# A change to a kernel

A Trainium2 kernel in raw Bass. Each change is traced through the code before it is run; then its result is given, and at the end why.

## The inputs

The reference program's inputs, by name, type and shape:

~~~text
x: float32 [8, 128, 512]
itok_B_3_7: int32 [8]
itok_Bx16_0_63: int32 [8, 16]
itok_B_207_1644: int32 [8]
L0_cond_A: float32 [8, 512, 16]
L0_cond_B: float32 [8, 16, 512]
L0_attn_weight_qkv: float32 [6144, 512]
L0_attn_weight_proj: float32 [512, 4096]
L0_cond2_Wq: float32 [4096, 512]
L0_cond2_Wk: float32 [1024, 512]
L0_cond2_Wv: float32 [1024, 512]
L0_cond2_Wo: float32 [512, 4096]
L0_cond2_q_norm_w: float32 [128]
L0_cond2_k_norm_w: float32 [128]
L0_cond2_k_cache: float32 [64, 32, 8, 128]
L0_cond2_v_cache: float32 [64, 32, 8, 128]
L0_ffn_W_base: float32 [512, 512]
L0_ffn_b_base: float32 [512]
L0_ffn_W_gate: float32 [8, 512]
L0_ffn_A: float32 [8, 16, 512]
L0_ffn_B: float32 [8, 512, 16]
~~~

## The kernel

This version passes the check below. Parts that the changes do not touch are left out, as marked.

~~~python
from contextlib import ExitStack
import numpy as np
import concourse.bass as bass
from concourse import mybir
F32 = mybir.dt.float32
F32R = mybir.dt.float32r
BF16 = mybir.dt.bfloat16
I32 = mybir.dt.int32
U32 = mybir.dt.uint32
ALU = mybir.AluOpType
ACT = mybir.ActivationFunctionType
AX = mybir.AxisListType
P = 128
N = 8
HID = 512
NC_ = HID // P
R = 16
G = 8
HG = 4
NH = G * HG
PAGE = 32
CACHED = 512
KC = CACHED // P
KEYS = CACHED + P
E = 8
SCALE = float(1.0 / np.sqrt(128.0))
# ... lines 27 to 33 left out
def inverse_frequencies():
    return (np.float32(1.0) / np.power(np.float32(10000.0), np.arange(0, P, 2, dtype=np.float32) / np.float32(P))
            ).astype(np.float32)
def block_program(nc, x, ids_adapter, table_pages, cache_len, lora_a, lora_b, w_qkv, w_proj, wq, wk, wv, wo,
                  q_norm, k_norm, k_cache, v_cache, w_base, b_base, w_gate, ex_a, ex_b, out):
# ... lines 39 to 41 left out
    with ctx:
        def at(name, shape, dt, kb):
            return nc.alloc_sbuf_tensor_at(name, shape, dt, offset=base0 + int(kb * KB))
        def sem(name):
            return ctx.enter_context(nc.semaphore(name))
# ... lines 47 to 51 left out
        xin = at("xin", [P, N, HID], F32, 32)
        folded = at("folded", [P, 5, P], F32, 48)
        fvs_hi = at("fvs_hi", [P, P], F32R, 51)
# ... lines 55 to 72 stand in the diff
        theta = at("theta", [P, N, 64], F32, 98)
        turns = at("turns", [P, N, 64], F32, 100)
        turns2 = at("turns2", [P, N, 64], F32, 102)
        sin_t = at("sin_t", [P, N, 64], F32, 104)
        cos_t = at("cos_t", [P, N, 64], F32, 106)
        maskall = at("maskall", [P, N, CACHED], BF16, 108)
        freqs = at("freqs", [P, 64], F32, 180)
        qn_b = at("qn_b", [P, P], F32, 180.25)
        kn_b = at("kn_b", [P, P], F32, 180.75)
        pages = at("pages", [P, N * 16], I32, 181.25)
        rmax = at("rmax", [P, N * HG], F32, 181.75)
        rden = at("rden", [P, N * HG], F32, 181.875)
        tabs = at("tabs", [P, N, 4, P], F32, 184)
# ... lines 86 to 105 left out
        kraw = at("kraw", [P, 2, KC, P], F32, 188)
        vraw = at("vraw", [P, 2, KC, P], F32, 192)
# ... lines 108 to 115 left out
        ebraw = at("ebraw", [P, E, NC_, R], F32, 160)
        ebj = at("ebj", [P, NC_, E, R], F32, 162)
# ... lines 118 to 127 left out
        hw = at("hw", [P, 2, E, R], F32, 176)
# ... lines 129 to 132 left out
        before = at("before", [P, E, E], F32, 182)
        ident = at("ident", [P, P], F32, 205)
        zl = at("zl", [P, N, R], F32, 205.5)
        SM = 206.0
        blockmask = at("blockmask", [P, N], F32, SM)
        pos = at("pos", [P, N], F32, SM + 0.03125)
        len_i = at("len_i", [P, N], I32, SM + 0.0625)
        len_f = at("len_f", [P, N], F32, SM + 0.09375)
        tok = at("tok", [P, 1], F32, SM + 0.125)
        id_sb = at("id_sb", [1, N], I32, SM + 0.15625)
# ... lines 143 to 150 left out
        idx_a = at("idx_a", [P, N * KC], I32, SM + 0.53125)
        idx_b = at("idx_b", [P, N * KC], I32, SM + 0.65625)
        slot8 = at("slot8", [P, 1], I32, SM + 0.78125)
        kvown = at("kvown", [P, 2, P], F32, SM + 0.8125)
        ps_a = ctx.enter_context(nc.psum_tensor("ps_a", [P, 2 * HID], F32))
        ps_b = ctx.enter_context(nc.psum_tensor("ps_b", [P, 2 * HID], F32))
        ps_t = [ctx.enter_context(nc.psum_tensor(f"ps_t{i}", [P, HID], F32)) for i in range(2)]
        ps_q = ctx.enter_context(nc.psum_tensor("ps_q", [P, HID], F32))
        ps_o = ctx.enter_context(nc.psum_tensor("ps_o", [P, HID], F32))
        ps_s = [ps_a, ps_b]
        HALF = KEYS // 2
        ps_k = ps_b[:, HID + HALF:HID + HALF + P]
        x2_d = nc.dram_tensor("x2_scratch", [N, P, HID], F32, kind="Internal").ap()
# ... lines 164 to 169 stand in the diff
        id_in = sem("id_in")
        lora_in = sem("lora_in")
        small_in = sem("small_in")
        pages_in = sem("pages_in")
        ident_ok = sem("ident_ok")
        bmask_ok = sem("bmask_ok")
# ... lines 176 to 182 stand in the diff
        zT_done = sem("zT_done")
        zl_full = sem("zl_full")
        zl_done = sem("zl_done")
        tb = sem("tb")
        sin_ok = sem("sin_ok")
        tab_out = sem("tab_out")
        idx_ok = sem("idx_ok")
        wq_in = [sem(f"wq_in{i}") for i in range(2)]
        wp_in = [sem(f"wp_in{i}") for i in range(2)]
        w_full = sem("w_full")
        w_done = sem("w_done")
        p_full = sem("p_full")
# ... lines 195 to 206 left out
        fo_hi = sem("fo_hi")
        fo_lo = sem("fo_lo")
        fv_in = [sem(f"fv_in{i}") for i in range(2)]
# ... lines 210 to 224 left out
        kg_in = [sem(f"kg_in{i}") for i in range(2)]
        vg_in = [sem(f"vg_in{i}") for i in range(2)]
# ... lines 227 to 303 left out
        def yt_bank(n):
            return ps_t[(END + n) % 2]
        LATE_DMAS = 3 + E
        TB_ALL = 32
# ... lines 308 to 326 left out
        def s_bank(pos):
            return ps_o if pos % 2 == 0 else ps_q
        def f_bank(h):
            return ps_a[:, (h % 2) * HID:(h % 2 + 1) * HID]
        def o_bank(s):
            return ps_b[:, (s % 2) * HID:(s % 2 + 1) * HID]
        def w_dst(wa, wo_t, wpar, t):
            one = bass.ds(wpar, 1)
# ... lines 335 to 349 left out
        def late_parts(bank, i, lo):
            b = ps_t[bank][:, :].rearrange("p (c m) -> p c m", c=NC_)
# ... lines 352 to 361 left out
        def _(sp):
            sp.dma_start(id_sb[:], ids_adapter.rearrange("(o n) -> o n", o=1)).then_inc(id_in, 16)
            for n in range(0, N, 2):
                sp.dma_start(xin[:, n:n + 2, :], x[n:n + 2].rearrange("n b i -> b n i")).then_inc(x_in[n // 2], 16)
            def load_w(g):
                sp.dma_start(wraw[g % 2][:], w_qkv[g * 6 * P:(g + 1) * 6 * P, :].rearrange("(t p) o -> p t o", p=P)
                             ).then_inc(wq_in[g % 2], 16)
# ... lines 369 to 390 stand in the diff
                sp.dma_start(tab[:, par, :, :].rearrange("p a d -> p (a d)"), tab_d[n]).then_inc(tab_in[par], 16)
                sp.dma_start(mask[:, par, 0:CACHED], mask_d[n]).then_inc(tab_in[par], 16)
            def load_wtile(g, t, slot):
                if t < HG:
                    src = wq[bass.ds(g * QW + t * P, P), :]
                elif t == HG:
                    src = wk[bass.ds(g * P, P), :]
                elif t == HG + 1:
                    src = wv[bass.ds(g * P, P), :]
                else:
# ... lines 401 to 437 stand in the diff
                    load_tables(1, 1)
            for s in range(N):
                sp.wait_ge(out2_done, N * (G - 1) + s + 1)
# ... lines 441 to 459 left out
            for n in range(N):
                step(G - 1, n, True)
                if n == 0:
# ... lines 463 to 470 left out
                    sp.dma_start(bias_b[:], b_base.rearrange("(o i) -> o i", o=1).broadcast_to([P, HID])
# ... lines 472 to 484 left out
        @block.gpsimd
        def _(pool):
            pool.memset(ident[:], 0.0).then_inc(ident_ok, 1)
# ... lines 488 to 493 stand in the diff
            pool.iota(keyidx[:], pattern=[[1, CACHED]], base=0, channel_multiplier=0,
                      allow_small_or_imprecise_dtypes=True).then_inc(iota_ok, 1)
            pool.iota(slot8[:], pattern=[[0, 1]], base=0, channel_multiplier=8).then_inc(iota_ok, 1)
            pool.wait_ge(bmask_ok, 1)
            pool.affine_select(out=blockmask[:], in_=blockmask[:], compare_op=ALU.is_ge, fill=0.0, base=0,
                               pattern=[[-R, N]], channel_multiplier=1).then_inc(bmask_ok, 1)
            pool.wait_ge(bmask_ok, 2)
            pool.affine_select(out=blockmask[:], in_=blockmask[:], compare_op=ALU.is_ge, fill=0.0, base=R - 1,
                               pattern=[[R, N]], channel_multiplier=-1).then_inc(bmask_ok, 1)
            pool.memset(halfs[:], -0.5).then_inc(iota_ok, 1)
            pool.memset(mask[:, :, CACHED:KEYS], 0.0).then_inc(iota_ok, 1)
            pool.wait_ge(pages_in, 16)
            pool.wait_ge(iota_ok, 5)
            for q in range(4):
                rows = slice(PAGE * q, PAGE * q + PAGE)
                pool.tensor_scalar(idx_a[rows, :], pages[rows, :].rearrange("p (m q) -> p m q", q=4)[:, :, q],
                                   float(PAGE * G), float(-PAGE * G * q), ALU.mult, ALU.add).then_inc(idx_ok, 1)
            pool.wait_ge(idx_ok, 4)
            pool.tensor_tensor(idx_a[:], idx_a[:], slot8[:].broadcast_to([P, N * KC]), ALU.add).then_inc(idx_ok, 1)
            pool.wait_ge(idx_ok, 5)
            def gather(rows_d, raw, arrived, idx, n, par):
                for c in range(KC):
                    k = n * KC + c
                    pool.indirect_dma_start(raw[:, par, c, :], None, rows_d,
                                            bass.IndirectOffsetOnAxis(idx[:, k:k + 1].bitcast(U32), 0)
                                            ).then_inc(arrived[par], 16)
            def z_products(g, s):
                if s == 0:
                    pool.wait_ge(prob, 4 * (g + 1))
                    if g == 0:
                        pool.wait_ge(tab_out, 32 * N)
# ... lines 525 to 527 left out
                for tp in range(s // 2 + 1):
                    pr = pairs_p[:, s, tp, :, :].unsqueeze(3).broadcast_to([P, HG, 2, R])
                    zz = zl[:, 2 * tp:2 * tp + 2, :].unsqueeze(1).broadcast_to([P, HG, 2, R])
                    out = z[:, Z_FIRST[s] + tp, :].rearrange("p (h t r) -> p h t r", h=HG, r=R)
                    ins = pool.tensor_tensor(out, pr, zz, ALU.mult)
                ins.then_inc(z_done, 1)
# ... lines 534 to 543 stand in the diff
                                   ).then_inc(st_pool, 1)
                wait_alone(pool, st_pool, J * 3 + 1)
                pool.tensor_tensor(rs[:, par, HG:], ms[:, par, HG:], halfs[:, HG:], ALU.pow).then_inc(rms_k, 1)
                wait_alone(pool, sqq_done, (J + 1) * HG + 1)
                pool.tensor_scalar(ms[:, par, 0:HG], ss[:, par, 0:HG], 1.0 / P, EPS_RMS, ALU.mult, ALU.add
# ... lines 549 to 552 left out
                pool.tensor_scalar(qs[:, par, :], rs[:, par, 0:HG], -SCALE, None, ALU.mult).then_inc(st_done, 1)
            stats(0, 0)
            def step(g, n, last):
# ... lines 556 to 558 left out
                if n == 0 and not last:
                    pool.tensor_scalar(idx_b[:], idx_a[:], 1.0, None, ALU.add).then_inc(ix_ok, 1)
                    wait_alone(pool, ix_ok, g * 2 + 1)
                idx = idx_a if n < N - 2 else idx_b
                if more:
                    wait_alone(pool, t_full, g * PER_G + PRO + sum(len(groups_of(m, last)) for m in range(n)))
                    gather(k_rows, kraw, kg_in, idx, (n + 2) % N, par)
                wait_alone(pool, vg_in[par], (g * 4 + n // 2 + 1) * 64)
                wait_alone(pool, pv_full, J + 1)
                pool.tensor_copy(v_hi[:, 0:KC, :], vraw[:, par, :, :]).then_inc(vc_hi, 1)
                wait_alone(pool, vc_hi, J + 1)
                pool.tensor_tensor(v_lo[:, 0:KC, :], vraw[:, par, :, :], v_hi[:, 0:KC, :].bitcast(F32),
                                   ALU.subtract).then_inc(vc_lo, 1)
                if more:
                    wait_alone(pool, vc_lo, J + 1)
                    gather(v_rows, vraw, vg_in, idx, (n + 2) % N, par)
                if not (last and n == N - 1):
                    stats(J + 1, 1 - par)
                if n == N - 1 and not last:
                    wait_alone(pool, kg_in[1], (g * 4 + 4) * 64)
                    wait_alone(pool, vg_in[1], (g * 4 + 4) * 64)
                    pool.tensor_copy(idx_a[:], idx_b[:]).then_inc(ix_ok, 1)
                    wait_alone(pool, ix_ok, g * 2 + 2)
                    wait_alone(pool, kg_in[1], (g * 4 + 5) * 64)
                    wait_alone(pool, vg_in[1], (g * 4 + 5) * 64)
                    wait_alone(pool, kg_in[0], (g * 4 + 5) * 64)
                    wait_alone(pool, vg_in[0], (g * 4 + 5) * 64)
# ... lines 586 to 600 left out
            for n in range(N):
                pool.wait_ge(x2r_in[n % 2], 16 * (n // 2 + 1))
                pool.tensor_tensor(x2r[:, n % 2, :], x2r[:, n % 2, :], bias_b[:], ALU.add).then_inc(x2b, 1)
        def mm3(pe, o, l_hi, l_lo, r_hi, r_lo, start, stop):
            pe.matmul(o, l_hi, r_lo, start=start, stop=False)
            pe.matmul(o, l_lo, r_hi, start=False, stop=False)
            return pe.matmul(o, l_hi, r_hi, start=False, stop=stop)
        @block.tensor
        def _(pe):
            pe.wait_ge(ident_ok, 2)
# ... lines 611 to 617 stand in the diff
            def ring(i, name, srcs):
                pos = t_pos(i, name)
                if pos >= 2:
                    freed, count = t_freed(*T_RING[pos - 2])
                    pe.wait_ge(freed, count)
                for c, src in enumerate(srcs):
                    mm = pe.transpose(ps_t[pos % 2][:, c * P:(c + 1) * P], src, ident[:])
                return mm
            def w_group(g, t):
# ... lines 627 to 629 left out
                ring(g, f"W{t}", [raw[:, :, j] for j in range(NC_)]).then_inc(w_full, 1)
            def p_group(g, h):
                if h == 0:
                    pe.wait_ge(wp_in[g % 2], 16 * (g // 2 + 1))
                ring(g, f"P{h}", [wpraw[g % 2][:, ot, h * P:(h + 1) * P] for ot in range(NC_)]).then_inc(p_full, 1)
# ... lines 635 to 642 left out
            def fold(g, t):
# ... lines 644 to 648 left out
                for j in range(NC_):
                    mm = pe.matmul(ps_a[:, t * P:(t + 1) * P], wT[:, t, j, :], aall[:, :, j, :],
                                   start=(j == 0), stop=(j == NC_ - 1))
                if t == 5:
                    mm.then_inc(fold_full, 1)
            def mix_product(g):
# ... lines 655 to 658 left out
                for h in range(HG):
                    mm = pe.matmul(o[:, h * P:(h + 1) * P], folded[:, h, :], folded[:, 4, :], start=True, stop=True)
                mm.then_inc(mix_full, 1)
            def scores_s(g, s):
# ... lines 663 to 668 left out
                o = s_bank(9 * g + 1 + s)[:, 0:HG * R * (s + 1)]
                pe.matmul(o.rearrange("p (h m) -> p h m", h=HG), zlT[:, s, :], mix[:, :, 0:R * (s + 1)],
                          start=True, stop=True).then_inc(y_full, 1)
            def fold_out(g, h):
# ... lines 673 to 677 left out
                mm3(pe, f_bank(h), fvs_hi[:, :], fvs_lo[:, :], wpT_hi[:, h, :], wpT_lo[:, h, :], True, True
                    ).then_inc(fo_full, 1)
            def z_out(i, s):
# ... lines 681 to 694 stand in the diff
                if s >= 2:
                    pe.wait_ge(x2t_lo, s - 1)
# ... lines 697 to 708 stand in the diff
                    mm = pe.matmul(ps_a[:, h * HID:(h + 1) * HID], bselT[:, c, :],
                                   xT[:, c, 4 * h:4 * h + 4, :].rearrange("p n b -> p (n b)"),
                                   start=(c == 0), stop=(c == NC_ - 1))
                mm.then_inc(zT_full, 1)
            w_group(0, 0)
            w_group(0, 1)
            pe.wait_ge(zT_done, 2)
            for n in range(N):
# ... lines 717 to 722 stand in the diff
            w_group(0, 3)
            fold(0, 2)
            w_group(0, 4)
# ... lines 726 to 790 left out
            def transposed(idx, bank, outs_ins):
                pe.wait_ge(t_lo, idx + 1)
                for o, i in outs_ins:
                    mm = pe.transpose(ps_t[bank][:, o * P:(o + 1) * P], i, ident[:])
                return mm.then_inc(t_full, 1)
# ... lines 796 to 798 left out
            def k_group(idx, bank, g, n):
                pe.wait_ge(kg_in[n % 2], (g * 4 + n // 2 + 1) * 64)
                transposed(idx, bank, [(c, kraw[:, n % 2, c, :]) for c in range(KC)])
            def project_q(n, wpar, cs):
                for c in cs:
                    wh, wl = (w[:, bass.ds(wpar, 1), c, 0:QW].rearrange("p a m -> p (a m)") for w in (wa_hi, wa_lo))
                    mm = mm3(pe, ps_q[:, :], x2T_hi[:, c, n, :], x2T_lo[:, c, n, :], wh, wl, c == 0, c == NC_ - 1)
                if cs[-1] == NC_ - 1:
                    mm.then_inc(aq_full, 1)
            def w0_tail(t):
                transposed(t, t % 2, [(c, wpraw[0][:, t, c * P:(c + 1) * P]) for c in range(NC_)])
            def project_kv(n, wpar):
                for c in range(NC_):
                    wh, wl = (w[:, bass.ds(wpar, 1), c, QW:PW].rearrange("p a m -> p (a m)") for w in (wa_hi, wa_lo))
                    mm = mm3(pe, ps_o[:, 0:2 * P], x2T_hi[:, c, n, :], x2T_lo[:, c, n, :], wh, wl,
                             c == 0, c == NC_ - 1)
                mm.then_inc(akv_full, 1)
# ... lines 816 to 858 left out
            def values(cs, own_group, last_head_group):
                for c in cs:
# ... lines 861 to 864 left out
                    mm = mm3(pe, ps_o[:, :], v_hi[:, c, :], v_lo[:, c, :], pT_hi[:, c, :], pT_lo[:, c, :],
                             c == 0, c == KC)
                if cs[-1] == KC:
                    mm.then_inc(pv_full, 1)
            def out_proj(wpar, heads):
                for h in heads:
                    wh, wl = (w[:, bass.ds(wpar, 1), h, :].rearrange("p a m -> p (a m)") for w in (wo_hi, wo_lo))
                    mm = mm3(pe, ps_o[:, :], oT_hi[:, h, :], oT_lo[:, h, :], wh, wl, h == 0, h == HG - 1)
                if heads[-1] == HG - 1:
                    mm.then_inc(f_full, 1)
            own_k(0)
            def late_group(i, bank, t):
# ... lines 877 to 882 left out
                elif t == 5:
                    pe.wait_ge(t_lo, i + 1)
                    for c in range(NC_):
                        mm = pe.transpose(ps_t[bank][:, c * P:c * P + E], gateraw[:, c * P:(c + 1) * P],
                                          ident[0:E, 0:E])
                    mm.then_inc(t_full, 1)
# ... lines 889 to 891 left out
            def step(g, n, first, last):
# ... lines 893 to 905 left out
                def scores(h, halves=(0, 1)):
                    s, q = ps_s[h % 2], slice(h * P, (h + 1) * P)
                    if 0 in halves:
                        pe.wait_ge(s_read, J * 4 + h + 1)
                        mm3(pe, s[:, 0:HALF], qT_hi[:, q], qT_lo[:, q], kT_hi[:, par, 0:HALF],
                            kT_lo[:, par, 0:HALF], True, True)
                    if 1 in halves:
                        if h == 0:
                            pe.wait_ge(kt_lo, J + 1)
                        mm3(pe, s[:, HID:HID + HALF], qT_hi[:, q], qT_lo[:, q], kT_hi[:, par, HALF:KEYS],
# ... lines 916 to 977 left out
            def y_transposes(n):
# ... lines 979 to 983 left out
                for c in range(NC_):
                    mm = pe.transpose(yt_bank(n)[:, c * P:(c + 1) * P], y[:, n, c * P:(c + 1) * P], ident[:])
                mm.then_inc(yt_full, 1)
            def gate(n):
# ... lines 988 to 990 left out
                for c in range(NC_):
                    mm = mm3(pe, ps_b[:, (n % 2) * HID:(n % 2) * HID + P + E], yT_hi[:, n % 2, c, :],
                             yT_lo[:, n % 2, c, :], gaT_hi[:, c, :], gaT_lo[:, c, :], c == 0, c == NC_ - 1)
                mm.then_inc(g_full, 1)
            def base(n):
                if n >= 2:
                    pe.wait_ge(fin_done, n - 1)
                for c in range(NC_):
                    mm = mm3(pe, ps_a[:, (n % 2) * HID:(n % 2 + 1) * HID], yT_hi[:, n % 2, c, :],
                             yT_lo[:, n % 2, c, :], wbT_hi[:, c, :], wbT_lo[:, c, :], c == 0, False)
                mm.then_inc(base_full, 1)
            def hw_transpose(n):
# ... lines 1003 to 1005 left out
                pe.transpose(ps_q[:, 0:P], hw[:, n % 2, :, :].rearrange("p e r -> p (e r)"), ident[:]
# ... lines 1007 to 1025 left out
                hw_transpose(n - 1)
                base(n)
                experts(n - 1)
            hw_transpose(N - 1)
# ... lines 1030 to 1038 stand in the diff
            def w_copy(g, t):
                act.wait_ge(w_full, 6 * g + t + 1)
                act.activation(wT[:, t, :, :], ring(g, f"W{t}")[:, :].rearrange("p (c b) -> p c b", c=NC_), ACT.Copy
                               ).then_inc(w_done, 1)
            def p_copy(g, h):
                act.wait_ge(p_full, HG * g + h + 1)
                act.activation(wpT_hi[:, h, :], ring(g, f"P{h}")[:, :], ACT.Copy).then_inc(p_hi, 1)
            def z_copy(i, j):
                act.wait_ge(zt_full, 5 * (i - 1) + j + 1)
                if i == 1 and j == 0:
                    act.wait_ge(sin_ok, 2)
                    act.wait_ge(tb, TB_ALL)
                act.activation(zT_hi[:, 4 * j:4 * j + 4, :].rearrange("p k m -> p (k m)"), ring(i, f"Z{j}")[:, :],
                               ACT.Copy).then_inc(zt_hi, 1)
            def c_copy(t):
                act.wait_ge(w0_full, t + 1)
                act.activation(w_dst(wa_hi, wo_hi, 0, t),
                               ring(G, f"C{t}")[:, :].rearrange("p (c m) -> p c m", c=NC_), ACT.Copy).then_inc(w0_hi, 1)
            def fold_copy(g):
                act.wait_ge(fold_full, g + 1)
                act.activation(folded[:, :, :].rearrange("p a m -> p (a m)"), ps_a[:, 0:5 * P], ACT.Copy
                               ).then_inc(fold_done, 1)
                act.activation(fvs_hi[:, :], ps_a[:, 5 * P:6 * P], ACT.Copy).then_inc(fvs_hi_ok, 1)
            def mix_copy(g):
                act.wait_ge(mix_full, g + 1)
                act.activation(mix[:, :, :].rearrange("p h m -> p (h m)"), s_bank(9 * g)[:, :], ACT.Copy
                               ).then_inc(mix_done, 1)
# ... lines 1066 to 1073 stand in the diff
                act.activation(sc, sc, ACT.Exp, scale=SCALE).then_inc(exp2, 1)
            def x2_hi(s):
                act.wait_ge(x2t_full, s + 1)
                act.activation(x2T_hi[:, :, s, :], f_bank(s).rearrange("p (c b) -> p c b", c=NC_), ACT.Copy
                               ).then_inc(x2t_hi, 1)
            act.wait_ge(tb, TB_ANGLES)
# ... lines 1080 to 1123 left out
            def copy_hi(idx, bank, dst, width=HID):
                act.wait_ge(t_full, idx + 1)
                src = ps_t[bank][:, 0:width]
                if len(dst.shape) == 3:
                    src = src.rearrange("p (c m) -> p c m", c=dst.shape[1])
                act.activation(dst, src, ACT.Copy).then_inc(t_hi, 1)
            def copy_kv(J):
                act.wait_ge(akv_full, J + 1)
                act.activation(kvown[:, :, :].rearrange("p a d -> p (a d)"), ps_o[:, 0:2 * P], ACT.Copy
# ... lines 1133 to 1137 left out
            def own_k_hi(J, par):
                act.wait_ge(kt_full, J + 1)
                act.activation(kT_hi[:, par, CACHED:KEYS], ps_k, ACT.Copy).then_inc(kt_hi, 1)
            def squares_q(J, par, heads=range(HG)):
                for h in heads:
# ... lines 1143 to 1145 left out
                    act.activation(squares[:], ps_q[:, h * P:(h + 1) * P], ACT.Square, accum_out=ss[:, par, h:h + 1]
# ... lines 1147 to 1164 left out
            def output_hi(count):
                act.wait_ge(pv_full, count + 1)
                act.activation(oT_hi[:, :, :].rearrange("p h m -> p (h m)"), ps_o[:, :], ACT.Copy).then_inc(o_hi, 1)
            def late_copy(idx, bank, i):
# ... lines 1169 to 1171 left out
                else:
                    dst = ebT[:, :].rearrange("p (o j) -> p j o", j=NC_)
                    src = ps_t[bank][:, :].rearrange("p (j o) -> p j o", j=NC_)
                act.activation(dst, src, ACT.Copy).then_inc(t_hi, 1)
            def step(g, n, first, last):
# ... lines 1177 to 1193 left out
                def own_v_hi():
                    act.wait_ge(kv_copied, J + 1)
                    act.wait_ge(pv_full, J + 1)
                    act.activation(v_hi[:, KC, :], kvown[:, 1, :], ACT.Copy).then_inc(vs_hi, 1)
                def normalise(h):
                    act.wait_ge(r_done, J * 4 + h + 1)
                    act.activation(sm[:, h, :], sm[:, h, :], ACT.Copy, scale=rd[:, h:h + 1]).then_inc(p_act, 1)
# ... lines 1201 to 1240 left out
            def y_copy(n):
# ... lines 1242 to 1245 left out
                act.activation(yT_hi[:, n % 2, :, :].rearrange("p c m -> p (c m)"), yt_bank(n)[:, :], ACT.Copy
# ... lines 1247 to 1251 left out
            def hw_copy(n):
                act.wait_ge(ht_full, n + 1)
                act.activation(hwT[:, n % 2, :], ps_q[:, 0:P], ACT.Copy).then_inc(ht_done, 1)
# ... lines 1255 to 1260 left out
                    y_copy(n + 1)
                if n >= 1:
                    hw_copy(n - 1)
# ... lines 1264 to 1275 stand in the diff
                c1 = 6.28125
                c2 = float(2 * np.pi - c1)
                magic = 1.5 * 2.0 ** 23
                dve.tensor_copy(len_f[:], len_i[:]).then_inc(tb, 1)
                dve.wait_ge(tb, 1)
                dve.tensor_scalar(pos[:], len_f[:], tok[:, 0:1], None, ALU.add).then_inc(tb, 1)
                dve.wait_ge(tb, 2)
                dve.tensor_tensor(theta[:], pos[:].unsqueeze(2).broadcast_to([P, N, 64]),
                                  freqs[:].unsqueeze(1).broadcast_to([P, N, 64]), ALU.mult).then_inc(tb, 1)
                dve.wait_ge(tb, 3)
                i = 3
                for dst, quarter in ((sin_t, 0.0), (cos_t, 0.25)):
                    dve.tensor_scalar(turns[:], theta[:], float(1 / (2 * np.pi)), quarter, ALU.mult, ALU.add
                                      ).then_inc(tb, 1)
                    dve.wait_ge(tb, i + 1)
                    dve.tensor_scalar(turns2[:], turns[:], magic, None, ALU.add).then_inc(tb, 1)
                    dve.wait_ge(tb, i + 2)
                    dve.tensor_scalar(turns[:], turns2[:], -magic, None, ALU.add).then_inc(tb, 1)
                    dve.wait_ge(tb, i + 3)
                    dve.scalar_tensor_tensor(out=turns2[:], in0=turns[:], scalar=-c1, in1=theta[:],
                                             op0=ALU.mult, op1=ALU.add).then_inc(tb, 1)
                    dve.wait_ge(tb, i + 4)
                    dve.scalar_tensor_tensor(out=dst[:], in0=turns[:], scalar=-c2, in1=turns2[:],
                                             op0=ALU.mult, op1=ALU.add).then_inc(tb, 1)
                    dve.wait_ge(tb, i + 5)
                    i += 5
                dve.tensor_scalar(cos_t[:], cos_t[:], float(np.pi / 2), None, ALU.add).then_inc(tb, 1)
                dve.wait_ge(tb, i + 1)
                for dst in (sin_t, cos_t):
                    dve.tensor_scalar(dst[:], dst[:], 3.1415925, -3.1415925, ALU.min, ALU.max).then_inc(tb, 1)
                assert i + 3 == TB_ANGLES
            def tables():
                dve.wait_ge(sin_ok, 2)
                for which, w in ((0, qn_b), (2, kn_b)):
                    for half in range(2):
                        wh = w[:, 64 * half:64 * half + 64].unsqueeze(1).broadcast_to([P, N, 64])
                        dve.tensor_tensor(tabs[:, :, which, 64 * half:64 * half + 64], cos_t[:], wh, ALU.mult
                                          ).then_inc(tb, 1)
                    dve.scalar_tensor_tensor(out=tabs[:, :, which + 1, 0:64], in0=sin_t[:], scalar=-1.0,
                                             in1=w[:, 64:128].unsqueeze(1).broadcast_to([P, N, 64]),
                                             op0=ALU.mult, op1=ALU.mult).then_inc(tb, 1)
                    dve.tensor_tensor(tabs[:, :, which + 1, 64:128], sin_t[:],
                                      w[:, 0:64].unsqueeze(1).broadcast_to([P, N, 64]), ALU.mult).then_inc(tb, 1)
                for n in range(N):
                    dve.tensor_scalar(maskall[:, n, :], keyidx[:], len_f[:, n:n + 1], MASKED, ALU.is_ge, ALU.mult
# ... lines 1321 to 1326 stand in the diff
                dve.wait_ge(zT_full, h + 1)
                dve.tensor_tensor(zlT[:, 4 * h:4 * h + 4, :],
                                  ps_a[:, h * HID:(h + 1) * HID].rearrange("p (n b) -> p n b", n=4),
                                  blockmask[:, 4 * h:4 * h + 4].unsqueeze(2).broadcast_to([P, 4, P]), ALU.mult
# ... lines 1331 to 1336 left out
            def ring(i, name):
                return ps_t[t_pos(i, name) % 2]
            def products_s(g, s):
                w = R * (s + 1)
# ... lines 1341 to 1344 left out
                zz = zl[:, 0:s + 1, :].rearrange("p n r -> p (n r)").unsqueeze(1).broadcast_to([P, HG, w])
                dve.tensor_tensor(prod[:, s % 2, :, 0:w], src, zz, ALU.mult).then_inc(y_done, 1)
            def sums_s(g, s):
# ... lines 1348 to 1350 left out
                dve.tensor_reduce(score[:, s, :, 0:s + 1],
                                  prod[:, s % 2, :, 0:R * (s + 1)].rearrange("p h (t r) -> p h t r", r=R),
                                  AX.X, ALU.add).then_inc(y_red, 1)
            def soft_rows():
                return soft[:, :, :, :].rearrange("p s h t -> p (s h) t")
            def soft_max(g):
# ... lines 1357 to 1362 left out
                dve.tensor_tensor(soft_rows(), sc, rmax[:, :].unsqueeze(2).broadcast_to([P, N * HG, N]), ALU.subtract
                                  ).then_inc(smx, 1)
            def soft_sum(g):
                dve.wait_ge(exp2, g + 1)
                dve.tensor_reduce(rden[:, :], soft_rows(), AX.X, ALU.add).then_inc(smx, 1)
# ... lines 1368 to 1372 left out
                rr = rden[:, :].rearrange("p (s h) -> p s h", h=HG).unsqueeze(3).broadcast_to([P, N, HG, 2])
                for tp in range(N // 2):
                    dve.tensor_tensor(pairs_p[:, :, tp, :, :], soft[:, :, :, 2 * tp:2 * tp + 2], rr, ALU.mult
                                      ).then_inc(prob, 1)
            def p_low(g, h):
                dve.wait_ge(p_hi, HG * g + h + 1)
                dve.tensor_tensor(wpT_lo[:, h, :], ring(g, f"P{h}")[:, :], wpT_hi[:, h, :].bitcast(F32), ALU.subtract
                                  ).then_inc(p_lo, 1)
            def z_low(i, j):
                dve.wait_ge(zt_hi, 5 * (i - 1) + j + 1)
                hi = zT_hi[:, 4 * j:4 * j + 4, :].rearrange("p k m -> p (k m)")
                dve.tensor_tensor(zT_lo[:, 4 * j:4 * j + 4, :].rearrange("p k m -> p (k m)"), ring(i, f"Z{j}")[:, :],
                                  hi.bitcast(F32), ALU.subtract).then_inc(zt_lo, 1)
            def c_low(t):
                dve.wait_ge(w0_hi, t + 1)
                dve.tensor_tensor(w_dst(wa_lo, wo_lo, 0, t),
                                  ring(G, f"C{t}")[:, :].rearrange("p (c m) -> p c m", c=NC_),
                                  w_dst(wa_hi, wo_hi, 0, t).bitcast(F32), ALU.subtract).then_inc(w0_lo, 1)
            def fold_low(g):
                dve.wait_ge(fvs_hi_ok, g + 1)
                dve.tensor_tensor(fvs_lo[:, :], ps_a[:, 5 * P:6 * P], fvs_hi[:, :].bitcast(F32), ALU.subtract
                                  ).then_inc(fvs_ok, 1)
# ... lines 1395 to 1402 stand in the diff
                dve.wait_ge(out2_full, N * g + s + 1)
                if g >= 1:
                    dve.wait_ge(out2_done, N * (g - 1) + s + 1)
                dve.tensor_tensor(xin[:, s, :], o_bank(s), xin[:, s, :], ALU.add).then_inc(out2_done, 1)
            def x2_low(s):
                dve.wait_ge(x2t_hi, s + 1)
                dve.tensor_tensor(x2T_lo[:, :, s, :], f_bank(s).rearrange("p (c b) -> p c b", c=NC_),
                                  x2T_hi[:, :, s, :].bitcast(F32), ALU.subtract).then_inc(x2t_lo, 1)
# ... lines 1411 to 1495 left out
            def copy_lo(idx, bank, hi, lo, width=HID):
                dve.wait_ge(t_hi, idx + 1)
                src = ps_t[bank][:, 0:width]
                if len(hi.shape) == 3:
                    src = src.rearrange("p (c m) -> p c m", c=hi.shape[1])
                dve.tensor_tensor(lo, src, hi.bitcast(F32), ALU.subtract).then_inc(t_lo, 1)
            def rope_q_parts(J, par):
                q = ps_q[:, :].rearrange("p (h d) -> p h d", h=HG)
                dve.wait_ge(aq_full, J + 1)
                dve.wait_ge(tab_in[par], tab_count(J, par))
                ta = tab[:, par, 0, :].unsqueeze(1).broadcast_to([P, HG, P])
                dve.tensor_tensor(rope_a[:, 0:HG, :], q, ta, ALU.mult).then_inc(ro_ab, 1)
                rope_q_half(par, 0)
            def rope_q_half(par, half):
                q = ps_q[:, :].rearrange("p (h d) -> p h d", h=HG)
                a, b = 64 * half, 64 * (1 - half)
                dve.tensor_tensor(rope_b[:, 0:HG, a:a + 64], q[:, :, b:b + 64],
                                  tab[:, par, 1, a:a + 64].unsqueeze(1).broadcast_to([P, HG, 64]), ALU.mult
                                  ).then_inc(ro_ab, 1)
            def rope_q(J):
                dve.wait_ge(ro_ab, (J + 1) * 3)
                dve.tensor_tensor(rope_a[:, 0:HG, :], rope_a[:, 0:HG, :], rope_b[:, 0:HG, :], ALU.add
                                  ).then_inc(rq_done, 1)
            def own_k_lo(J, par):
                dve.wait_ge(kt_hi, J + 1)
                dve.tensor_tensor(kT_lo[:, par, CACHED:KEYS], ps_k, kT_hi[:, par, CACHED:KEYS].bitcast(F32),
                                  ALU.subtract).then_inc(kt_lo, 1)
            def rope_k(J, par):
# ... lines 1524 to 1526 left out
                dve.scalar_tensor_tensor(out=rope_a[:, HG, :], in0=k, scalar=r, in1=tab[:, par, 2, :],
                                         op0=ALU.mult, op1=ALU.mult).then_inc(rk_ab, 1)
                for half in range(2):
                    a, b = 64 * half, 64 * (1 - half)
                    dve.scalar_tensor_tensor(out=rope_b[:, HG, a:a + 64], in0=k[:, b:b + 64], scalar=r,
                                             in1=tab[:, par, 3, a:a + 64], op0=ALU.mult, op1=ALU.mult
                                             ).then_inc(rk_ab, 1)
                dve.wait_ge(rk_ab, (J + 1) * 3)
                dve.tensor_tensor(rope_a[:, HG, :], rope_a[:, HG, :], rope_b[:, HG, :], ALU.add).then_inc(rk_done, 1)
# ... lines 1536 to 1564 left out
            def output_lo(count):
                dve.wait_ge(o_hi, count)
                dve.tensor_tensor(oT_lo[:, :, :].rearrange("p h m -> p (h m)"), ps_o[:, :],
                                  oT_hi[:, :, :].rearrange("p h m -> p (h m)").bitcast(F32), ALU.subtract
                                  ).then_inc(o_lo, 1)
            def add_output(count, m, new=False):
# ... lines 1571 to 1576 left out
                else:
                    dve.tensor_tensor(y[:, m, :], ps_o[:, :], y[:, m, :], ALU.add).then_inc(f_done, 1)
            def step(g, n, first, last):
# ... lines 1580 to 1585 left out
                def group(name):
                    i, bank = t_index(n, name, last)
                    if name[0] == "L":
# ... lines 1589 to 1591 left out
                        else:
                            lo, src = late_parts(bank, int(name[1:]), 1)
                            hi, _ = late_parts(bank, int(name[1:]), 0)
                            dve.tensor_tensor(lo, src, hi.bitcast(F32), ALU.subtract).then_inc(t_lo, 1)
# ... lines 1596 to 1599 left out
                def least(h):
# ... lines 1601 to 1605 left out
                    dve.tensor_tensor_reduce(out=sm[:, h, :].rearrange("p (b k) -> p b k", b=2), in0=halves,
                                             in1=mask[:, par, :].rearrange("p (b k) -> p b k", b=2),
                                             scale=qs[:, par, h:h + 1], scalar=3.0e38, op0=ALU.add, op1=ALU.min,
# ... lines 1609 to 1612 left out
                def normalise(h):
                    reciprocal(h)
                    dve.wait_ge(r_done, J * 4 + h + 1)
                    dve.tensor_scalar(sm[:, h, :], sm[:, h, :], rd[:, h:h + 1], None, ALU.mult).then_inc(p_dve, 1)
# ... lines 1617 to 1629 left out
                dve.tensor_tensor(v_lo[:, KC, :], kvown[:, 1, :], v_hi[:, KC, :].bitcast(F32), ALU.subtract
# ... lines 1631 to 1671 left out
            def route(n):
# ... lines 1673 to 1714 left out
                dve.scalar_tensor_tensor(out=hw[:, i, :, :], in0=g_ps[:, 0:P].rearrange("p (e r) -> p e r", r=R),
                                         scalar=inv, in1=wgt.unsqueeze(2).broadcast_to([P, E, R]),
                                         op0=ALU.mult, op1=ALU.mult).then_inc(hw_done, 1)
            def finish(n):
# ... lines 1719 to 1722 left out
                dve.tensor_tensor(fin[:, n % 2, :], ps_a[:, (n % 2) * HID:(n % 2 + 1) * HID], x2r[:, n % 2, :],
                                  ALU.add).then_inc(fin_done, 1)
# ... lines 1725 to 1750 left out
    for i, (shape, dtype) in enumerate(_OUTS):
# ... lines 1752 to 1757 left out
~~~

## The check

Each version is built for the chip and then run in the instruction-level simulator with its race detector on. The run must end, and the outputs must be finite and agree with the reference within bounds. A version can fail by a data race, a semaphore race, a deadlock, NaN or inf, wrong values, a read of memory that it has not written, or a refusal by the build. The simulator fills memory that was never written with NaN and refuses most reads of bytes that still belong to an earlier tile.

## Change 1, to the kernel above

~~~diff
--- before.py
+++ after.py
@@ -55,18 +55,19 @@
         fvs_lo = at("fvs_lo", [P, P], F32R, 51.5)
         mix = at("mix", [P, HG, P], F32, 52)
         aall = at("aall", [P, N, NC_, R], F32, 54)
-        fv_hi = [at("fv0_hi", [P, 4, HID], F32R, 56), at("fv1_hi", [P, 4, HID], F32R, 72)]
-        fv_lo = [at("fv0_lo", [P, 4, HID], F32R, 64), at("fv1_lo", [P, 4, HID], F32R, 80)]
+        fv = [at("fv0", [P, 4, 2, HID], F32R, 56), at("fv1", [P, 4, 2, HID], F32R, 72)]
         zT_hi = at("zT_hi", [P, Z_TILES, P], F32R, 88)
         zT_lo = at("zT_lo", [P, Z_TILES, P], F32R, 98)
         z = at("z", [P, Z_TILES, P], F32, 108)
-        st_hi = at("st_hi", [P, HG, HID], F32R, 118)
-        st_lo = at("st_lo", [P, HG, HID], F32R, 126)
+        st = at("st", [P, HG, 2, HID], F32R, 118)
         score = at("score", [P, N, HG, N], F32, 134)
         soft = at("soft", [P, N, HG, N], F32, 135)
         pairs_p = at("pairs_p", [P, N, N // 2, HG, 2], F32, 182)
         wT = at("wT", [P, 6, NC_, P], F32, 136)
         zlT = at("zlT", [P, N, P], F32, 168)
+        adapt = at("adapt", [P, 1], I32, 183)
+        row16 = at("row16", [P, 1], I32, 183.03125)
+        rows_b = at("rows_b", [P, 1], I32, 183.0625)
         xT = at("xT", [P, NC_, N, P], F32, 72)
         bsel = at("bsel", [P, HID], F32, 88)
         bselT = at("bselT", [P, NC_, P], F32, 90)
@@ -164,6 +165,8 @@
         tab_d = nc.dram_tensor("tab_scratch", [N, P, 4 * P], F32, kind="Internal").ap()
         mask_d = nc.dram_tensor("mask_scratch", [N, P, CACHED], BF16, kind="Internal").ap()
         freq_d = nc.inline_tensor(inverse_frequencies().reshape(1, 64), "rotary_freqs").ap()
+        row_d = nc.inline_tensor((np.arange(P, dtype=np.int32) % R).reshape(P, 1), "row_in_adapter").ap()
+        b_rows = lora_b.rearrange("a r i -> (a r) i")
         k_rows = k_cache.rearrange("a s g d -> (a s g) d")
         v_rows = v_cache.rearrange("a s g d -> (a s g) d")
         x_in = [sem(f"x_in{i}") for i in range(N // 2)]
@@ -176,7 +179,9 @@
         iota_ok = sem("iota_ok")
         xt_full = sem("xt_full")
         xt_act = sem("xt_act")
-        xt_dve = sem("xt_dve")
+        adapt_in = sem("adapt_in")
+        row_ok = sem("row_ok")
+        bsel_in = sem("bsel_in")
         bt_full = sem("bt_full")
         bt_done = sem("bt_done")
         zT_full = sem("zT_full")
@@ -369,22 +374,14 @@
             def load_wp(g):
                 sp.dma_start(wpraw[g % 2][:], w_proj[:, g * QW:(g + 1) * QW].rearrange("(t p) e -> p t e", p=P)
                              ).then_inc(wp_in[g % 2], 16)
-            sp.dma_start(len_i[:], cache_len.rearrange("(o n) -> o n", o=1).broadcast_to([P, N])).then_inc(small_in, 16)
-            sp.dma_start(freqs[:], freq_d.broadcast_to([P, 64])).then_inc(small_in, 16)
-            sp.dma_start(qn_b[:], q_norm.rearrange("(o d) -> o d", o=1).broadcast_to([P, P])).then_inc(small_in, 16)
-            sp.dma_start(kn_b[:], k_norm.rearrange("(o d) -> o d", o=1).broadcast_to([P, P])).then_inc(small_in, 16)
-            sp.dma_start(pages[:], table_pages.rearrange("(o n) k -> o (n k)", o=1).broadcast_to([P, N * 16])
-                         ).then_inc(pages_in, 16)
+            load_w(0)
+            load_wp(0)
             sp.wait_ge(id_in, 16)
             for n in range(N):
                 a_id = sp.value_load(id_sb[0:1, n:n + 1], min_val=0, max_val=7)
-                sp.dma_start(bsel[R * n:R * n + R, :],
-                             lora_b[bass.ds(a_id, 1), :, :].rearrange("a r i -> (a r) i")).then_inc(lora_in, 16)
                 sp.dma_start(aall[:, n, :, :].rearrange("p j r -> p (j r)"),
                              lora_a[bass.ds(a_id, 1), :, :].rearrange("a (p j) r -> (a p) (j r)", j=NC_)
                              ).then_inc(lora_in, 16)
-            load_w(0)
-            load_wp(0)
             load_w(1)
             load_wp(1)
             def load_tables(n, par):
@@ -401,37 +398,29 @@
                     src = wo[(t - 6) * P:(t - 5) * P, bass.ds(g * QW, QW)]
                 sp.dma_start(wtile[:, slot, :], src).then_inc(wt_in[slot], 16)
             def scatter(g, h):
-                sp.wait_ge(fo_hi, HG * g + h + 1)
-                for tp in range(4):
-                    sp.dma_start(fv_hi[g % 2][2 * R * h:2 * R * h + 2 * R, tp, :].bitcast(F32),
-                                 st_hi[2 * R * tp:2 * R * tp + 2 * R, h, :].bitcast(F32)).then_inc(fv_in[g % 2], 16)
                 sp.wait_ge(fo_lo, HG * g + h + 1)
                 for tp in range(4):
-                    sp.dma_start(fv_lo[g % 2][2 * R * h:2 * R * h + 2 * R, tp, :].bitcast(F32),
-                                 st_lo[2 * R * tp:2 * R * tp + 2 * R, h, :].bitcast(F32)).then_inc(fv_in[g % 2], 16)
+                    sp.dma_start(fv[g % 2][2 * R * h:2 * R * h + 2 * R, tp, :, :].rearrange("p a m -> p (a m)"
+                                                                                          ).bitcast(F32),
+                                 st[2 * R * tp:2 * R * tp + 2 * R, h, :, :].rearrange("p a m -> p (a m)").bitcast(F32)
+                                 ).then_inc(fv_in[g % 2], 16)
             for g in range(G):
-                sp.wait_ge(w_full, 6 * (g + 1))
+                if g == 0:
+                    sp.wait_ge(tb, TB_ALL)
+                    for n in range(N):
+                        sp.dma_start(tab_d[n], tabs[:, n, :, :].rearrange("p a d -> p (a d)")).then_inc(tab_out, 16)
+                        sp.dma_start(mask_d[n], maskall[:, n, :]).then_inc(tab_out, 16)
+                for h in range(HG):
+                    scatter(g, h)
                 if g + 2 < G:
                     load_w(g + 2)
+                    load_wp(g + 2)
                 if g == G - 2:
                     sp.dma_start(wraw[0][:, 0:HG, :], wq[0:QW, :].rearrange("(t p) i -> p t i", p=P)
                                  ).then_inc(w0_in, 16)
                     sp.dma_start(wraw[0][:, HG, :], wk[0:P, :]).then_inc(w0_in, 16)
                     sp.dma_start(wraw[0][:, HG + 1, :], wv[0:P, :]).then_inc(w0_in, 16)
-                if g == 0:
-                    sp.wait_ge(tb, TB_ALL)
-                    for n in range(N):
-                        sp.dma_start(tab_d[n], tabs[:, n, :, :].rearrange("p a d -> p (a d)")).then_inc(tab_out, 16)
-                        sp.dma_start(mask_d[n], maskall[:, n, :]).then_inc(tab_out, 16)
-                scatter(g, 0)
-                scatter(g, 1)
-                sp.wait_ge(p_full, HG * (g + 1))
-                if g + 2 < G:
-                    load_wp(g + 2)
-                if g == G - 2:
                     sp.dma_start(wpraw[0][:], wo[:, 0:QW].rearrange("(t p) e -> p t e", p=P)).then_inc(w0_in, 16)
-                scatter(g, 2)
-                scatter(g, 3)
                 if g == 1:
                     sp.wait_ge(tab_out, 32 * N)
                     load_tables(0, 0)
@@ -488,6 +477,13 @@
             pool.wait_ge(ident_ok, 1)
             pool.affine_select(out=ident[:], in_=ident[:], compare_op=ALU.not_equal, fill=1.0, base=0,
                                pattern=[[-1, P]], channel_multiplier=1).then_inc(ident_ok, 1)
+            pool.wait_ge(adapt_in, 32)
+            pool.tensor_scalar(rows_b[:], adapt[:], float(R), None, ALU.mult).then_inc(row_ok, 1)
+            pool.wait_ge(row_ok, 1)
+            pool.tensor_tensor(rows_b[:], rows_b[:], row16[:], ALU.add).then_inc(row_ok, 1)
+            pool.wait_ge(row_ok, 2)
+            pool.indirect_dma_start(bsel[:, :], None, b_rows,
+                                    bass.IndirectOffsetOnAxis(rows_b[:, 0:1].bitcast(U32), 0)).then_inc(bsel_in, 16)
             pool.memset(blockmask[:], 1.0).then_inc(bmask_ok, 1)
             pool.iota(tok[:], pattern=[[0, 1]], base=0, channel_multiplier=1,
                       allow_small_or_imprecise_dtypes=True).then_inc(iota_ok, 1)
@@ -534,10 +530,10 @@
             for g in range(G):
                 for s in range(N):
                     z_products(g, s)
-                if g == 1:
-                    for n in range(2):
-                        gather(k_rows, kraw, kg_in, idx_a, n, n)
-                        gather(v_rows, vraw, vg_in, idx_a, n, n)
+                if g in (3, 4):
+                    gather(k_rows, kraw, kg_in, idx_a, g - 3, g - 3)
+                if g in (5, 6):
+                    gather(v_rows, vraw, vg_in, idx_a, g - 5, g - 5)
             def stats(J, par):
                 wait_alone(pool, sq_done, J + 1)
                 pool.tensor_scalar(ms[:, par, HG:], ss[:, par, HG:], 1.0 / P, EPS_RMS, ALU.mult, ALU.add
@@ -611,7 +607,7 @@
             for n in range(N):
                 pe.wait_ge(x_in[n // 2], 16)
                 if n >= 2:
-                    pe.wait_ge(xt_act if n % 2 == 0 else xt_dve, n // 2)
+                    pe.wait_ge(xt_act, n - 1)
                 for c in range(NC_):
                     mm = pe.transpose(ps_t[n % 2][:, c * P:(c + 1) * P], xin[:, n, c * P:(c + 1) * P], ident[:])
                 mm.then_inc(xt_full, 1)
@@ -681,14 +677,14 @@
                 g = i - 1
                 k0, k1 = Z_FIRST[s], Z_FIRST[s] + s // 2
                 if s == 0:
-                    pe.wait_ge(fv_in[g % 2], 16 * 32 * (g // 2 + 1))
+                    pe.wait_ge(fv_in[g % 2], 16 * 16 * (g // 2 + 1))
                 pe.wait_ge(zt_lo, 5 * g + k1 // 4 + 1)
                 if N * g + s >= 2:
                     pe.wait_ge(out2_done, N * g + s - 1)
                 for k in range(k0, k1 + 1):
                     tp = k - k0
-                    mm = mm3(pe, o_bank(s), zT_hi[:, k, :], zT_lo[:, k, :], fv_hi[g % 2][:, tp, :],
-                             fv_lo[g % 2][:, tp, :], k == k0, k == k1)
+                    mm = mm3(pe, o_bank(s), zT_hi[:, k, :], zT_lo[:, k, :], fv[g % 2][:, tp, 0, :],
+                             fv[g % 2][:, tp, 1, :], k == k0, k == k1)
                 mm.then_inc(out2_full, 1)
             def x2_transposes(s):
                 pe.wait_ge(out2_done, N * (G - 1) + s + 1)
@@ -697,12 +693,11 @@
                 for c in range(NC_):
                     mm = pe.transpose(f_bank(s)[:, c * P:(c + 1) * P], xin[:, s, c * P:(c + 1) * P], ident[:])
                 mm.then_inc(x2t_full, 1)
-            pe.wait_ge(lora_in, 32 * N)
+            pe.wait_ge(bsel_in, 16)
             for c in range(NC_):
                 mm = pe.transpose(ps_q[:, c * P:(c + 1) * P], bsel[:, c * P:(c + 1) * P], ident[:])
             mm.then_inc(bt_full, 1)
-            pe.wait_ge(xt_act, 4)
-            pe.wait_ge(xt_dve, 4)
+            pe.wait_ge(xt_act, N)
             pe.wait_ge(bt_done, 1)
             for h in range(2):
                 for c in range(NC_):
@@ -717,6 +712,7 @@
                 mm = pe.matmul(ps_o[:, n * R:(n + 1) * R], zlT[:, n, :], ident[:, n * R:(n + 1) * R],
                                start=True, stop=True)
             mm.then_inc(zl_full, 1)
+            pe.wait_ge(lora_in, 16 * N)
             fold(0, 0)
             w_group(0, 2)
             fold(0, 1)
@@ -1030,9 +1026,18 @@
             experts(N - 1)
         @block.scalar
         def _(act):
-            for n in range(0, N, 2):
+            act.dma_start(adapt[:], ids_adapter.rearrange("(n o) -> n o", o=1).unsqueeze(1).broadcast_to([N, R, 1])
+                          ).then_inc(adapt_in, 16)
+            act.dma_start(row16[:], row_d).then_inc(adapt_in, 16)
+            act.dma_start(len_i[:], cache_len.rearrange("(o n) -> o n", o=1).broadcast_to([P, N])).then_inc(small_in, 16)
+            act.dma_start(freqs[:], freq_d.broadcast_to([P, 64])).then_inc(small_in, 16)
+            act.dma_start(qn_b[:], q_norm.rearrange("(o d) -> o d", o=1).broadcast_to([P, P])).then_inc(small_in, 16)
+            act.dma_start(kn_b[:], k_norm.rearrange("(o d) -> o d", o=1).broadcast_to([P, P])).then_inc(small_in, 16)
+            act.dma_start(pages[:], table_pages.rearrange("(o n) k -> o (n k)", o=1).broadcast_to([P, N * 16])
+                          ).then_inc(pages_in, 16)
+            for n in range(N):
                 act.wait_ge(xt_full, n + 1)
-                act.activation(xT[:, :, n, :], ps_t[0][:, :].rearrange("p (c b) -> p c b", c=NC_), ACT.Copy
+                act.activation(xT[:, :, n, :], ps_t[n % 2][:, :].rearrange("p (c b) -> p c b", c=NC_), ACT.Copy
                                ).then_inc(xt_act, 1)
             def ring(i, name):
                 return ps_t[t_pos(i, name) % 2]
@@ -1066,8 +1071,8 @@
             def out_copy(g, h):
                 act.wait_ge(fo_full, HG * g + h + 1)
                 if g >= 1 and h == 0:
-                    act.wait_ge(fv_in[(g - 1) % 2], 16 * 32 * ((g - 1) // 2 + 1))
-                act.activation(st_hi[:, h, :], f_bank(h), ACT.Copy).then_inc(fo_hi, 1)
+                    act.wait_ge(fv_in[(g - 1) % 2], 16 * 16 * ((g - 1) // 2 + 1))
+                act.activation(st[:, h, 0, :], f_bank(h), ACT.Copy).then_inc(fo_hi, 1)
             def soft_exp(g):
                 act.wait_ge(smx, 4 * g + 2)
                 sc = soft[:, :, :, :].rearrange("p s h t -> p (s h t)")
@@ -1264,12 +1269,6 @@
             hw_copy(N - 1)
         @block.vector
         def _(dve):
-            for n in range(1, N, 2):
-                dve.wait_ge(xt_full, n + 1)
-                dve.tensor_copy(xT[:, :, n, :], ps_t[1][:, :].rearrange("p (c b) -> p c b", c=NC_)
-                                ).then_inc(xt_dve, 1)
-            dve.wait_ge(bt_full, 1)
-            dve.tensor_copy(bselT[:, :, :].rearrange("p c m -> p (c m)"), ps_q[:, :]).then_inc(bt_done, 1)
             def angles():
                 dve.wait_ge(small_in, 64)
                 dve.wait_ge(iota_ok, 5)
@@ -1321,6 +1320,8 @@
                                       ).then_inc(tb, 1)
                 assert TB_ANGLES + 8 + N == TB_ALL
             angles()
+            dve.wait_ge(bt_full, 1)
+            dve.tensor_copy(bselT[:, :, :].rearrange("p c m -> p (c m)"), ps_q[:, :]).then_inc(bt_done, 1)
             dve.memset(score[:], NEG).then_inc(smx0, 1)
             dve.wait_ge(bmask_ok, 3)
             for h in range(2):
@@ -1395,8 +1396,8 @@
             def out_low(g, h):
                 dve.wait_ge(fo_hi, HG * g + h + 1)
                 if g >= 1 and h == 0:
-                    dve.wait_ge(fv_in[(g - 1) % 2], 16 * 32 * ((g - 1) // 2 + 1))
-                dve.tensor_tensor(st_lo[:, h, :], f_bank(h), st_hi[:, h, :].bitcast(F32), ALU.subtract
+                    dve.wait_ge(fv_in[(g - 1) % 2], 16 * 16 * ((g - 1) // 2 + 1))
+                dve.tensor_tensor(st[:, h, 1, :], f_bank(h), st[:, h, 0, :].bitcast(F32), ALU.subtract
                                   ).then_inc(fo_lo, 1)
             def x2_sum(i, s):
                 g = i - 1
~~~

### Trace

1. The hunks in order.
 - SBUF: `fv_hi`/`fv_lo` become `fv` (16 KiB each at 56 and 72), and `st_hi`/`st_lo` become `st` at 118. New `adapt`, `row16`, `rows_b` sit at 183.
 - DRAM: `row_d` and `b_rows`.
 - Semaphores: `xt_dve` goes; `adapt_in`, `row_ok`, `bsel_in` come.
 - SP: small loads leave, `load_w(0)`/`load_wp(0)` come first, and the per-adapter `bsel` loads go. `scatter` makes 4 DMAs per head instead of 8. Waits on `w_full` and `p_full` go, and reloads follow the scatters.
 - Pool: the adapter row index and an indirect gather into `bsel`. The K/V gathers move from g = 1 to g = 3..6.
 - PE: `xt_act` counts, `fv_in` counts, the `bsel_in` wait, a later `lora_in` wait.
 - ACT: seven DMAs and all eight `xT` copies. `st` is the target of `out_copy`.
 - DVE: `xT` copies gone, the `bselT` copy placed after `angles()`, `out_low` on `st`.

2. Layout. `fv0` is 4·2·512·4 = 16384 B, so 56–72; `fv1` is 72–88; `st` is 118–134. These are exactly the spans of the old pairs. `pairs_p` is 8·4·4·2·4 = 1024 B, 182–183, and `tabs` starts at 184. The three new words at 183, 183.03125 and 183.0625 KiB are 32 B apart and meet no printed tile. Tiles of the omitted allocation lines cannot be compared.

3. Who fills `adapt`? `ids_adapter.rearrange("(n o) -> n o", o=1).unsqueeze(1).broadcast_to([N, R, 1])` yields [8, 16, 1] with a zero step in the middle: 128 words in order, each id 16 times. The destination is [128, 1], the same count, so partition p gets id[p // 16]. Would the differing ranks be refused? The elements agree in number and order, and a DMA source may repeat. The Trainium skill's DMA page allows a broadcast source and picks the engine count from both patterns' slowest dims (8 and 128, giving 8), so the two sides need not share dims on the chip. Whether the builder compares shapes is not visible; a small risk stays.

4. Index arithmetic. `rows_b = adapt*16`, then `+ row16`, with `row16[p] = p % 16`. For p = 0 the row is 16·id0; for p = 37 it is 16·id2 + 5; for p = 127 it is 16·id7 + 15. `b_rows` flattens `a r`, so `bsel[16n+r]` is `lora_b[id_n, r]`, as before. `adapt_in` gets 16 + 16 and the wait is 32, its whole total. Pool waits `row_ok` 1 before the in-place add and 2 before the gather. Both int32 ops have the form of the existing `idx_a` ops, and the gather has the form of the K/V gathers. `bsel` at 88–90 is read by PE after `bsel_in` 16; closed.

5. Can Pool's new wait stall the rest? It needs only two ACT DMAs, issued first on ACT with no wait. After it come `bmask_ok` and the five `iota_ok` increments (`tok`, `keyidx`, `slot8`, `halfs`, mask memset). DVE's `angles()` needs `iota_ok` 5 and `small_in` 64, which four ACT DMAs supply. `pages_in` 16 has its one DMA. No cycle.

6. Front transposes. PE writes `ps_t[n % 2]` and for n ≥ 2 waits `xt_act` n − 1. At n = 2 it needs 1, so copy 0 of bank 0 is finished; at n = 3 it needs 2, copy 1; at n = 7 it needs 6, copy 5. ACT reads bank n % 2 after `xt_full` n + 1. The later `xt_act` N wait precedes both the reads of `xT` and `w_group(0, 0)`, so the ring reuses released banks.

7. Does the late `bselT` copy deadlock? DVE finishes `angles()`, then waits `bt_full` 1, which PE raises after `bsel_in`. PE waits `bt_done` before the `zT` matmuls. `angles()` depends on nothing from PE. ACT's `wait_ge(tb, TB_ANGLES)` follows its `xT` copies, which only need PE's transposes. `theta` through `cos_t` occupy 98–108, clear of `xT` (72–88), `bsel` and `bselT` (88–92).

8. `lora_in` now receives 8 × 16 = 128, and PE waits `16 * N` = 128 immediately before `fold(0, 0)`, the first printed reader of `aall`. That total is exact.

9. Scatter. SP waits `fo_lo` HG·g+h+1; DVE raised it after `fo_hi`, so both halves of `st[:, h]` are written. Source and destination are each [32, 1024], with h and the (hi, lo) pair adjacent: 4 KiB contiguous per partition. Index 0 is hi, index 1 lo, and `z_out` passes `fv[..., 0, :]` and `fv[..., 1, :]` in that role. Per g, 4 heads × 4 tp = 16 DMAs, 256 increments. Waits are 256·(g//2+1): g = 0 asks 256, g = 2 asks 512, g = 7 asks 1024 on index 1 after four trips. `out_copy` and `out_low` use the same figure for g − 1 before overwriting `st`.

10. Removed waits: may `load_w(g+2)` overwrite `wraw[g % 2]` while `w_group(g)` reads it? Before it, SP has passed `scatter(g, 3)`, hence `fo_lo` 4g + 4, hence `fo_full`, raised by `fold_out(g, 3)`. That product needs `fvs`, made from `ps_a` columns of `fold(g, 5)`, which consumes `wT[:, 5]`, made from the last W group's transposes. Its `wpT` operand comes from P transposes of `wpraw[g % 2]`, head 3 being the last. The Trainium skill's tensor engine page states matmuls start and complete in program order, so every earlier read is over. The `w0_in` loads at g = 6 follow the same point; their order within `w0_in` is unchanged.

11. Opposite danger: does PE need group g + 2's weights before `fold_out(g, 3)`? `load_w(0)` and `load_w(1)` come up front, and `load_w(2)` after group 0's scatters. Printed code runs group 0's W groups, and ring positions place W, P of g with Z of g − 1 in one iteration. That leaves the reload a full group ahead. The loop itself is omitted, so exact interleaving is not shown.

12. At g = 0 SP still waits `tb` TB_ALL before the scatters, as it did. `tables()` needs `sin_ok`, which rests on ACT and `angles()` in the printed lines. `load_tables` at g = 1 still follows `tab_out`.

13. Gathers: g = 3, 4 fetch K for n = 0, 1; g = 5, 6 fetch V for n = 0, 1. Each is 4 × 16 = 64 on its own parity, as the later waits of 64 expect. `kraw`/`vraw` (188–196) lie on `tabs`, and Pool waits `tab_out` 32·N at g = 0 first, so they are safe.

14. Weighing. The riskiest new access is the reload of `wraw`/`wpraw` without its old waits; `sp.wait_ge(fo_lo, HG * g + h + 1)` closes it. What remains is the `adapt` DMA's unequal ranks at the build, and omitted allocations near 183 KiB. Neither yields a failure from printed lines, so a pass is forecast.

Verdict before the run: it passes the check (chance of passing: 77 in 100).

### Result

The version failed with a data race.

~~~text
RaceCondition: Serialization hazard (Pool instruction with Q7 core 2 reading SBUF partitions 32-47 then Pool instruction with Q7 core 0 reading SBUF partitions 32-47): the earlier instruction completes at semaphore $115 >= 16 and engine Pool has only waited for $115 >= 0 when the current instruction issues; two Q7 cores both reading, or both writing, the same 16 SBUF partitions at the same time can corrupt data and hang the Pool engine (seen on trn2 hardware). Make the Pool engine wait for the earlier instruction's completion before it issues the current one.
Earlier instruction:
I-1000 :  PL DMACopy out=[dt.float32@bsel_77_set:[[512, 128], [1, 512]]] in=[dt.float32@in_L0_cond_B_dram_set:[[512, 128], [1, 512]], dt.uint32@rows_b_75_set:[[1, 128], [1, 1]], R[Pool_last_index_998]] queue=qPoolDynamic mode=Copy oob_is_err=True cce_op=AluOpType.bypass single_packet=False ant_dge_precooked=False  update:S[bsel_in]+=16
Current instruction:
I-1014 :  PL TensorScalarPtr out=[dt.int32@idx_a_156_set+1024:[[32, 32], [1, 32]]] in=[dt.int32@pages_88_set+4097:[[128, 32], [4, 32]], 256, -256] op0=AluOpType.mult reverse0=False op1=AluOpType.add reverse1=False apply_transpose=False is_tensor_scalar_addr=False is_scalar_tensor_tensor=False is_tensor_tensor_scan=False negate_second_output=False  update:S[idx_ok]++1
~~~

## Trying a fix

The earlier line, I-1000, is the new `bsel` gather; $115 is its `bsel_in`, 16 on completion. It reads `rows_b` on 128 partitions from 0, so core 2 reads 32-47. The current line, I-1014, is the `idx_a` loop at q = 1: `idx_a` offset 1024 over 32-element rows starts at partition 32, `pages` offset 4097 is 32·128 + 1, and -256 is `-PAGE * G * q`. Counted from partition 32, its core 0 also reads 32-47. Pool waits for `pages_in` and `iota_ok`, never for `bsel_in`; only PE does. The change's added gather thus stays open. Pool must wait for `bsel_in` 16 before the loop. There it covers q = 2 and 3 too, while the printed instructions between keep each core on its own partitions. No other printed Pool loop starts above partition 0.

~~~diff
--- before.py
+++ after.py
@@ -501,4 +501,5 @@
             pool.wait_ge(pages_in, 16)
             pool.wait_ge(iota_ok, 5)
+            pool.wait_ge(bsel_in, 16)
             for q in range(4):
                 rows = slice(PAGE * q, PAGE * q + PAGE)
~~~

`bsel_in` has one producer and a total of 16, so the added wait means that the gather has finished before any shifted `idx_a` slice starts. The gather needs only `row_ok` 2, already passed on Pool, so no cycle arises, and PE may wait on the same count. No space changes. The remaining risk is a second fault in the moved K/V gathers or the reloads behind `fo_lo`, whose loops are partly unprinted; a pass is likelier. Chance of passing: 82 in 100.

The patched version passed the check.

The pass confirms that the missing Pool wait on `bsel_in` was the fault; the patched version was not run on a chip. The wait cures it and keeps the whole change. It gives up only the overlap of the gather with the `idx_a` work, including the harmless trip q = 0. A wait placed inside the loop ahead of q = 1 would spare that trip.

## Why change 1 failed

The rule that decides the case is in the message: two Q7 cores may not read the same 16 partitions at once. A Pool compute instruction counts its cores from its operand's start partition. Before the change no printed indirect DMA stood ahead of the `q` loop; the K/V gathers come after it. The hazard is real on trn2, where it can corrupt data or hang the Pool engine.

The trace in hindsight. Step 4 fell short. It traced the `row_ok` waits before the gather and PE's wait on `bsel_in` after it, and rested on the remark that "the gather has the form of the K/V gathers". It did not ask what Pool itself issues while the gather's index read may be outstanding. Step 5 listed the increments and waits that follow on Pool, but tested them only for deadlock and did not reach the reads of the `q` loop.

The likeness of form hid a difference of place: the new gather is ahead of `rows = slice(PAGE * q, PAGE * q + PAGE)`, which starts at 32, 64 and 96 for q = 1, 2 and 3. That slice, with no `bsel_in` wait above it on Pool, showed the conflict.

Step 14 therefore named the wrong riskiest access, and its sentence on what remains is false: it leaves out the gather's read of `rows_b`. The rank doubt of step 3 did not matter: the build accepted that DMA, and the patched version passed with it unchanged.

To carry over. When an instruction is moved or added on the Pool queue, an indirect DMA with its index read included, compare its start partition with those of the Pool instructions around it. If a different Q7 core of each reads, or of each writes, the same 16 partitions, the later one must be ordered by a wait or an explicit drain after the completion of the earlier one.
